# A change to a kernel

A Trainium2 kernel in Tile. Each change is traced through the code before it is run; then its result is given, and at the end why.

## The inputs

The reference program's inputs, by name, type and shape:

~~~text
L0_attn_hidden_states: float32 [2, 512, 512]
L0_attn_Wq: float32 [512, 4096]
L0_attn_bq: float32 [4096]
L0_attn_Wk: float32 [512, 4096]
L0_attn_bk: float32 [4096]
L0_attn_Wv: float32 [512, 4096]
L0_attn_bv: float32 [4096]
L0_attn_Wo: float32 [4096, 512]
L0_attn_bo: float32 [512]
L0_attn_gq: float32 [4096]
L0_attn_gk: float32 [4096]
L0_ffn_W_base: float32 [512, 512]
L0_ffn_b_base: float32 [512]
L0_ffn_W_gate: float32 [8, 512]
L0_ffn_W_thr: float32 [1, 512]
L0_ffn_b_thr: float32 [1]
L0_ffn_A: float32 [8, 16, 512]
L0_ffn_B: float32 [8, 512, 16]
~~~

## The kernel

This version passes the check below.

~~~python
from contextlib import ExitStack
import concourse.bass as bass
import concourse.tile as tile
from concourse import mybir
from concourse.bass import ts
from concourse.bass_isa import ReduceOp
from concourse.masks import make_identity
from concourse._compat import with_exitstack
F32 = mybir.dt.float32
AF = mybir.ActivationFunctionType
ALU = mybir.AluOpType
AX = mybir.AxisListType
P = 128
S = 512
D = 512
H = 32
INNER = H * P
NT = S // P
NK = D // P
GH = 4
E, R = 8, 16
ET = mybir.EngineType
IN_ORDER = {ET.PE, ET.DVE, ET.Activation, ET.Pool}
LN_EPS = 1e-5
RMS_EPS = 1e-6
@with_exitstack
def kernel_body(ctx: ExitStack, tc: tile.TileContext, x, wq, wk, wv, wo, vecs, rows, wbase, gates, bexp, out):
    nc = tc.nc
    B = x.shape[0]
    N = H * B
    const = ctx.enter_context(tc.tile_pool(name="const", bufs=1))
    xpool = ctx.enter_context(tc.tile_pool(name="xpool", bufs=B * NT))
    npool = ctx.enter_context(tc.tile_pool(name="npool", bufs=B * NK))
    vpool = ctx.enter_context(tc.tile_pool(name="vpool", bufs=2 * B * NT))
    qpool = ctx.enter_context(tc.tile_pool(name="qpool", bufs=5))
    kpool = ctx.enter_context(tc.tile_pool(name="kpool", bufs=5))
    opool = ctx.enter_context(tc.tile_pool(name="opool", bufs=GH * B + 10))
    spool = ctx.enter_context(tc.tile_pool(name="spool", bufs=3))
    tmp = ctx.enter_context(tc.tile_pool(name="tmp", bufs=6))
    wpool = ctx.enter_context(tc.tile_pool(name="wpool", bufs=4))
    small = ctx.enter_context(tc.tile_pool(name="small", bufs=4))
    psum = ctx.enter_context(tc.tile_pool(name="psum", bufs=4, space=bass.MemoryType.PSUM))
    dram = ctx.enter_context(tc.tile_pool(name="dram", bufs=1, space=bass.MemoryType.DRAM))
    def tt(name):
        return tmp.tile([P, 512], F32, tag="tmp", name=name)
    def wide(name):
        return spool.tile([P, NT, 512], F32, tag="wide", name=name)
    def pt(name, tag):
        return psum.tile([P, 512], F32, tag=tag, name=name)
    def load_x(b, t, name):
        xt = xpool.tile([P, D], F32, tag="x", name=f"{name}{b}_{t}")
        nc.sync.dma_start(out=xt, in_=x[b, ts(t, P), :])
        return xt
    def load_w(src, name):
        w = wpool.tile([P, 4, 512], F32, tag="w", name=name)
        nc.sync.dma_start(out=w, in_=src.rearrange("(c p) f -> p c f", p=P))
        return w
    xs = [[load_x(b, t, "x") for t in range(NT)] for b in range(B)]
    wq0 = load_w(wq[:, ts(0, GH * P)], "w_q0")
    ident = const.tile([P, P], F32, tag="ident", name="ident")
    make_identity(nc, ident)
    ones = const.tile([P, P], F32, tag="ones", name="ones")
    nc.gpsimd.memset(ones, 1.0)
    epst = const.tile([P, 3], F32, tag="epst", name="epst")
    nc.gpsimd.memset(epst[:, 0:1], LN_EPS)
    nc.gpsimd.memset(epst[:, 1:2], RMS_EPS)
    nc.gpsimd.memset(epst[:, 2:3], P * RMS_EPS)
    vec = const.tile([P, 5, H], F32, tag="vec", name="vec")
    nc.sync.dma_start(out=vec, in_=vecs)
    bq, bk, bv = (vec[:, i, :] for i in range(3))
    row = const.tile([P, 2 * D + 1], F32, tag="row", name="row")
    nc.sync.dma_start(out=row, in_=rows.partition_broadcast(P))
    bo_b, bbase_b, bthr = row[:, 0:D], row[:, D : 2 * D], row[:, 2 * D : 2 * D + 1]
    gate_sb = const.tile([P, NK, E * R + E + 1], F32, tag="gate", name="gate_sb")
    nc.sync.dma_start(out=gate_sb, in_=gates.rearrange("(c p) f -> p c f", p=P))
    bexp_sb = const.tile([P, D], F32, tag="bexp", name="bexp_sb")
    nc.sync.dma_start(out=bexp_sb, in_=bexp)
    def normed(pairs, name):
        waiting = []
        def scale():
            i, dst, src, mv, rs = waiting.pop(0)
            nc.vector.reciprocal(rs, rs)
            shift = small.tile([P, 1], F32, tag="shift", name=f"shift_{name}_{i}")
            nc.vector.scalar_tensor_tensor(shift, mv[:, 0:1], -1.0, rs, ALU.mult, ALU.mult)
            nc.scalar.activation(dst, src, AF.Identity, bias=shift, scale=rs)
            return i
        for i, (dst, src) in enumerate(pairs):
            st = small.tile([P, 6], F32, tag="st", name=f"st_{name}_{i}")
            mv = small.tile([P, 2], F32, tag="mv", name=f"mv_{name}_{i}")
            nc.vector.bn_stats(st, src)
            nc.vector.bn_aggr(mv, st)
            rs = small.tile([P, 1], F32, tag="rs", name=f"rs_{name}_{i}")
            nc.scalar.activation(rs, mv[:, 1:2], AF.Sqrt, bias=epst[:, 0:1], scale=1.0)
            waiting.append((i, dst, src, mv, rs))
            if i > 0:
                yield scale()
        yield scale()
    def norm_transposed(tiles, name, tag):
        n = wide(f"n_{name}")
        pss = [pt(f"nt_{name}_{c}", tag) for c in range(NK)]
        for i in normed([(n[:, i, :], t) for i, t in enumerate(tiles)], name):
            for c in range(NK):
                nc.tensor.transpose(pss[c][:, ts(i, P)], n[:, i, ts(c, P)], ident)
        outs = []
        for c in range(NK):
            o = npool.tile([P, 512], F32, tag="nT", name=f"nT_{name}_{c}")
            if c % 2 == 0:
                nc.vector.tensor_copy(o, pss[c])
            else:
                nc.scalar.copy(o, pss[c])
            outs.append(o)
        return outs
    def project(xTs, w_src, bias, name, pool, keep, accs, first=None):
        for g in range(H // GH):
            w = first if g == 0 and first is not None else load_w(w_src[:, ts(g, GH * P)], f"w_{name}{g}")
            turns = [(j, b) for j in range(GH) for b in range(B)]
            if first is not None and g == 0:
                turns.sort(key=lambda turn: turn[1])
            for j, b in turns:
                h = g * GH + j
                if b == len(xTs):
                    xTs.append(norm_transposed(xs[b], f"a{b}", "aux"))
                ps = pt(f"ps_{name}{b}_{h}", "ps")
                for c in range(NK):
                    nc.tensor.matmul(ps, w[:, c, ts(j, P)], xTs[b][c], start=(c == 0), stop=(c == NK - 1))
                o = pool.tile([P, 512], F32, tag=name, name=f"{name}{b}_{h}")
                nc.vector.tensor_scalar(o, ps, bias[:, h : h + 1], None, ALU.add)
                nc.sync.dma_start(out=keep[b, h], in_=o)
                if h == 0:
                    nc.scalar.activation(accs[b], o, AF.Square)
                else:
                    sq = tt(f"sq_{name}{b}_{h}")
                    nc.scalar.activation(sq, o, AF.Square)
                    nc.gpsimd.tensor_tensor(accs[b], accs[b], sq, ALU.add)
                yield h, b
    def attention():
        xTs = [norm_transposed(xs[0], "a0", "aux")]
        gqk = const.tile([P, H], F32, tag="gqk", name="gqk")
        nc.vector.tensor_tensor(gqk, vec[:, 3, :], vec[:, 4, :], ALU.mult)
        same = const.tile([P, 4, 32], F32, tag="same", name="same")
        for i in range(4):
            rows32 = slice(32 * i, 32 * i + 32)
            for j in range(4):
                nc.vector.tensor_copy(same[rows32, j, :], ident[rows32, rows32])
        rqs = [const.tile([P, 512], F32, tag=f"rq{b}", name=f"rq{b}") for b in range(B)]
        rks = [const.tile([P, NT], F32, tag=f"rk{b}", name=f"rk{b}") for b in range(B)]
        keptq = dram.tile([B, H, P, 512], F32, tag="q", name="keptq")
        keptk = dram.tile([B, H, P, 512], F32, tag="k", name="keptk")
        accq = [xpool.tile([P, 512], F32, tag="x", name=f"accq{b}") for b in range(B)]
        acck = [xpool.tile([P, 512], F32, tag="x", name=f"acck{b}") for b in range(B)]
        for _ in project(xTs, wq, bq, "q", qpool, keptq, accq, wq0):
            pass
        for turn in project(xTs, wk, bk, "k", kpool, keptk, acck):
            if turn == (1, 0):
                for b in range(B):
                    ssq = pt(f"ssq{b}", "aux")
                    nc.tensor.matmul(ssq, ones, accq[b], start=True, stop=True)
                    nc.scalar.activation(rqs[b], ssq, AF.Sqrt, bias=epst[:, 1:2], scale=1.0 / INNER)
                    nc.vector.reciprocal(rqs[b], rqs[b])
        def key_scales(b):
            ssk = pt(f"ssk{b}", "aux")
            for t in range(NT):
                nc.tensor.matmul(ssk[:, t : t + 1], acck[b][:, ts(t, P)], ones[:, 0:1], start=True, stop=True)
            nc.scalar.activation(rks[b], ssk[:, 0:NT], AF.Sqrt, bias=epst[:, 2:3], scale=float(P) / INNER)
            nc.vector.reciprocal(rks[b], rks[b])
        vs, wvs, wos = {}, {}, {}
        def load_wv(g):
            if g < H // GH:
                wvs[g] = load_w(wv[:, ts(g, GH * P)], f"wv{g}")
        def load_wo(g):
            wos[g] = load_w(wo[ts(g, GH * P), :], f"wo{g}")
        def values(g, n):
            b, t = divmod(n, NT)
            ps = pt(f"psv{b}_{g}_{t}", "aux")
            for c in range(NK):
                nc.tensor.matmul(ps, xTs[b][c][:, ts(t, P)], wvs[g][:, c, :], start=(c == 0), stop=(c == NK - 1))
            v = vpool.tile([P, 512], F32, tag="v", name=f"v{b}_{g}_{t}")
            nc.scalar.copy(v, ps)
            vs[b, g, t] = v
        qs, kk = {}, {}
        def fetch(i):
            h, b = divmod(i, B)
            k = kpool.tile([P, 512], F32, tag="k", name=f"kh{b}_{h}")
            nc.sync.dma_start(out=k, in_=keptk[b, h])
            q = qpool.tile([P, 512], F32, tag="q", name=f"qh{b}_{h}")
            nc.sync.dma_start(out=q, in_=keptq[b, h])
            qs[i], kk[i] = q, k
        def scaled(i):
            h, b = divmod(i, B)
            nc.vector.scalar_tensor_tensor(qs[i], qs[i], gqk[:, h : h + 1], rqs[b], ALU.mult, ALU.mult)
        ss, ms = {}, {}
        def scores(i):
            h, b = divmod(i, B)
            s = wide(f"s{b}_{h}")
            for k in range(NT):
                ps = pt(f"pss{b}_{h}_{k}", "ps")
                nc.tensor.matmul(ps, kk[i][:, ts(k, P)], qs[i], start=True, stop=True)
                nc.scalar.activation(s[:, k, :], ps, AF.Copy, scale=rks[b][:, k : k + 1])
            m = tt(f"m{b}_{h}")
            nc.vector.tensor_tensor(m, s[:, 0, :], s[:, 1, :], ALU.max)
            nc.vector.tensor_tensor(m, m, s[:, 2, :], ALU.max)
            nc.vector.tensor_tensor(m, m, s[:, 3, :], ALU.max)
            top = tt(f"top{b}_{h}")
            nc.gpsimd.partition_all_reduce(top, m, P, ReduceOp.max)
            ss[i], ms[i] = s, top
        def sums(i):
            s = ss[i]
            d = tt(f"d{i}")
            nc.vector.tensor_tensor(d, s[:, 0, :], s[:, 1, :], ALU.add)
            nc.vector.tensor_tensor(d, d, s[:, 2, :], ALU.add)
            nc.vector.tensor_tensor(d, d, s[:, 3, :], ALU.add)
            return d
        def turned(i, d):
            dT = tt(f"dT{i}")
            nc.vector.transpose(dT, d)
            part = small.tile([P, 16], F32, tag="part", name=f"part{i}")
            nc.vector.tensor_reduce(part, dT.rearrange("p (j r) -> p j r", r=32), AX.X, ALU.add)
            return part
        def reciprocals(i, part):
            psd = pt(f"psd{i}", "aux")
            nc.tensor.matmul(psd[:, 0:16], same.rearrange("p i c -> p (i c)"), part, start=True, stop=True)
            inv = small.tile([P, 16], F32, tag="inv", name=f"inv{i}")
            nc.vector.reciprocal(inv, psd[:, 0:16])
            r = tt(f"r{i}")
            nc.vector.transpose(
                r.rearrange("p (j c) -> p j c", c=32), inv.unsqueeze(2).to_broadcast([P, 16, 32])
            )
            return r
        def exponentials(i):
            s, top = ss[i], ms[i]
            nc.vector.tensor_tensor(s, s, top.unsqueeze(1).to_broadcast([P, NT, 512]), ALU.subtract)
            nc.scalar.activation(s, s, AF.Exp)
        os = {}
        def weighted(i):
            h, b = divmod(i, B)
            g, j = divmod(h, GH)
            po = pt(f"o{b}_{h}", "ps")
            for k in range(NT):
                nc.tensor.matmul(po, vs[b, g, k][:, ts(j, P)], ss[i][:, k, :], start=(k == 0), stop=(k == NT - 1))
            return po
        def divided(i, po, r):
            h, b = divmod(i, B)
            o = opool.tile([P, 512], F32, tag="o", name=f"oh{b}_{h}")
            nc.vector.tensor_tensor(o, po, r, ALU.mult)
            nc.scalar.activation(o, o, AF.Identity, bias=bv[:, h : h + 1], scale=1.0)
            os[b, h] = o
        ys = [xpool.tile([P, 512], F32, tag="x", name=f"y{n}") for n in range(B * NT)]
        def outward(g, n):
            b, t = divmod(n, NT)
            ps = pt(f"psy{b}_{g}_{t}", "aux")
            for j in range(GH):
                o = os[b, g * GH + j]
                nc.tensor.matmul(ps, o[:, ts(t, P)], wos[g][:, j, :], start=(j == 0), stop=(j == GH - 1))
            return lambda: nc.vector.tensor_tensor(ys[n], ps, bo_b if g == 0 else ys[n], ALU.add)
        G = GH * B
        NG = H // GH
        v_tasks = {i: [] for i in range(N)}
        for k in range(NT):
            v_tasks[k // 2].append((0, NT + k))
        for k in range(G):
            v_tasks[2 + k * 6 // G].append((1, k))
        for i in range(G, N - G):
            v_tasks[i].append((i // G + 1, i % G))
        o_tasks = {i: [] for i in range(N)}
        early = G * (NG - 2) * 7 // 8
        for k in range(G * (NG - 1)):
            i = G + k * 8 // 7 if k < early else N - G + (k - early) * G // (G * (NG - 1) - early)
            o_tasks[i].append((k // G, k % G))
        load_wv(0)
        load_wv(1)
        for i in range(3):
            fetch(i)
        for i in range(2):
            scaled(i)
        for n in range(NT):
            if n >= 2:
                key_scales(n - 2)
            values(0, n)
        scores(0)
        exponentials(0)
        for i in range(N):
            g, n = divmod(i, G)
            if i + 3 < N:
                fetch(i + 3)
            if i + 2 < N:
                scaled(i + 2)
            if n == 4:
                load_wo(g)
                load_wv(g + 2)
            d = sums(i)
            if i + 1 < N:
                scores(i + 1)
            adds = [outward(*task) for task in o_tasks[i]]
            for task in v_tasks[i]:
                values(*task)
            part = turned(i, d)
            if i + 1 < N:
                exponentials(i + 1)
            for add in adds:
                add()
            po = weighted(i)
            divided(i, po, reciprocals(i, part))
        again = [[kpool.tile([P, 512], F32, tag="k", name=f"xr{b}_{t}") for t in range(NT)] for b in range(B)]
        for b in range(B):
            for t in range(NT):
                nc.sync.dma_start(out=again[b][t], in_=x[b, ts(t, P), :])
        wb = load_w(wbase, "wb")
        adds = [outward(NG - 1, n) for n in range(NT)]
        for add in adds:
            add()
        adds = [outward(NG - 1, NT + n) for n in range(NT)]
        for b in range(B):
            x2 = ys[b * NT : (b + 1) * NT]
            for _ in residual(again[b], x2, f"r{b}"):
                pass
            if b == 0:
                first = ffn(0, x2, wb)
                next(first)
                for add in adds:
                    add()
                next(first)
            else:
                second = ffn(1, x2, wb)
                next(second)
                next(first)
                next(second)
                next(second)
                for _ in first:
                    pass
                for _ in second:
                    pass
    def residual(xts, ys, name):
        for i in normed([(y, y) for y in ys], name):
            nc.vector.tensor_tensor(ys[i], ys[i], xts[i], ALU.add)
            yield i
    def ffn(b, xs, w):
        xT = norm_transposed(xs, f"f{b}", "ps" if b == 0 else "aux")
        yield
        hs = tmp.tile([P, NT, E * R + E + 1], F32, tag="hs", name=f"hs{b}", bufs=1)
        for t in range(NT):
            ps = pt(f"hg{b}_{t}", "aux")
            for c in range(NK):
                nc.tensor.matmul(
                    ps[:, 0 : E * R + E + 1], xT[c][:, ts(t, P)], gate_sb[:, c, :], start=(c == 0), stop=(c == NK - 1)
                )
            nc.scalar.copy(hs[:, t, :], ps[:, 0 : E * R + E + 1])
        pss = []
        for t in range(NT):
            ps = pt(f"f{b}_{t}", "ps")
            for c in range(NK):
                nc.tensor.matmul(ps, xT[c][:, ts(t, P)], w[:, c, :], start=(c == 0), stop=False)
            pss.append(ps)
        yield
        def sm(name, n=NT):
            return small.tile([P, n], F32, tag=name, name=f"{name}{b}", bufs=1)
        def per_token(v):
            return v.unsqueeze(2).to_broadcast([P, NT, E])
        gl = hs[:, :, E * R : E * R + E]
        mx = sm("gmx")
        nc.vector.tensor_reduce(mx, gl, AX.X, ALU.max)
        ew = small.tile([P, NT, E], F32, tag="ew", name=f"ew{b}", bufs=1)
        nc.vector.tensor_tensor(ew, gl, per_token(mx), ALU.subtract)
        nc.scalar.activation(ew, ew, AF.Exp)
        thr = sm("thr")
        nc.scalar.activation(thr, hs[:, :, E * R + E], AF.Sigmoid, bias=bthr, scale=1.0)
        nc.vector.tensor_scalar(thr, thr, 1.0 / 8.0, None, ALU.mult)
        se = sm("gse")
        nc.vector.tensor_reduce(se, ew, AX.X, ALU.add)
        nc.vector.reciprocal(se, se)
        nc.vector.tensor_tensor(ew, ew, per_token(se), ALU.mult)
        nc.vector.tensor_tensor(ew, ew, per_token(thr), ALU.subtract)
        nc.vector.tensor_scalar(ew, ew, 0.0, None, ALU.max)
        ws = sm("gws")
        nc.vector.tensor_reduce(ws, ew, AX.X, ALU.add)
        iz = sm("giz")
        nc.vector.tensor_scalar(iz, ws, 0.0, None, ALU.is_equal)
        nc.vector.tensor_tensor(ws, ws, iz, ALU.add)
        nc.vector.reciprocal(ws, ws)
        nc.vector.tensor_scalar(ws, ws, 2.0, None, ALU.mult)
        nc.vector.tensor_tensor(ew, ew, per_token(ws), ALU.mult)
        pst = pt(f"hT{b}", "aux")
        for t in range(NT):
            hw = tt(f"hw{b}_{t}")
            nc.vector.tensor_tensor(
                hw[:, 0 : E * R].rearrange("p (e r) -> p e r", r=R),
                hs[:, t, 0 : E * R].rearrange("p (e r) -> p e r", r=R),
                ew[:, t, :].unsqueeze(2).to_broadcast([P, E, R]),
                ALU.mult,
            )
            nc.tensor.transpose(pst[:, ts(t, P)], hw[:, 0:P], ident)
        hT = tt(f"hwT{b}")
        nc.scalar.copy(hT, pst)
        zs = []
        for t in range(NT):
            nc.tensor.matmul(pss[t], hT[:, ts(t, P)], bexp_sb, start=False, stop=True)
            z = vpool.tile([P, 512], F32, tag="v", name=f"z{b}_{t}")
            nc.vector.tensor_tensor(z, pss[t], bbase_b, ALU.add)
            zs.append(z)
        yield
        for t in residual(xs, zs, f"z{b}"):
            nc.sync.dma_start(out=out[b, ts(t, P), :], in_=zs[t])
    with tc.manual_schedule(engines=IN_ORDER):
        attention()
def kernel(
    L0_attn_hidden_states, L0_attn_Wq, L0_attn_bq, L0_attn_Wk, L0_attn_bk, L0_attn_Wv, L0_attn_bv, L0_attn_Wo,
    L0_attn_bo, L0_attn_gq, L0_attn_gk, L0_ffn_W_base, L0_ffn_b_base, L0_ffn_W_gate, L0_ffn_W_thr, L0_ffn_b_thr,
    L0_ffn_A, L0_ffn_B,
):
    import numpy as np
    import concourse.bacc as bacc
    from concourse.bass_utils import run_bass_kernel_spmd
    head_vectors = [L0_attn_bq, L0_attn_bk, L0_attn_bv, L0_attn_gq, L0_attn_gk]
    arrays = {
        "x": L0_attn_hidden_states,
        "wq": L0_attn_Wq,
        "wk": L0_attn_Wk,
        "wv": L0_attn_Wv,
        "wo": L0_attn_Wo,
        "vecs": np.stack([np.asarray(v).reshape(H, P).T for v in head_vectors], axis=1),
        "rows": np.concatenate([np.asarray(v).reshape(-1) for v in (L0_attn_bo, L0_ffn_b_base, L0_ffn_b_thr)]),
        "wbase": np.asarray(L0_ffn_W_base).T,
        "gates": np.concatenate(
            [np.asarray(L0_ffn_A).reshape(E * R, D), np.asarray(L0_ffn_W_gate), np.asarray(L0_ffn_W_thr)], axis=0
        ).T,
        "bexp": np.asarray(L0_ffn_B).transpose(0, 2, 1).reshape(E * R, D),
    }
    arrays = {f"in_{k}": np.ascontiguousarray(v) for k, v in arrays.items()}
    shape = arrays["in_x"].shape
    nc = bacc.Bacc("TRN2", target_bir_lowering=False, num_devices=1)
    args = [nc.dram_tensor(k, v.shape, mybir.dt.from_np(v.dtype), kind="ExternalInput").ap() for k, v in arrays.items()]
    args.append(nc.dram_tensor("out", shape, F32, kind="ExternalOutput").ap())
    with tile.TileContext(nc) as tc:
        kernel_body(tc, *args)
    r = run_bass_kernel_spmd(nc, [arrays], core_ids=[0])
    return r.results[0]["out"]
~~~

## The check

Each version is built for the chip and then run in the instruction-level simulator with its race detector on. The run must end, and the outputs must be finite and agree with the reference within bounds. A version can fail by a data race, a semaphore race, a deadlock, NaN or inf, wrong values, a read of memory that it has not written, or a refusal by the build. The simulator fills memory that was never written with NaN and refuses most reads of bytes that still belong to an earlier tile. Tile gives a tile its slot at its first write; tiles of one tag take their slots in the order in which the code first writes them, while other ready work may be reordered; a deadlock over slots is found when the kernel is built. The race detector takes semaphore waits and drains, with what follows from them, as order. Queue order serves between TensorE's matmuls and transposes, except in the row-tile case below; on another engine it does not order a compute instruction's write after an earlier compute instruction's read, whatever the distance. It also counts as data races, when nothing orders them, two engines on one PSUM bank and 32-partition quadrant, reads included; two matmuls from different row tiles of one tiling mode into one bank and quadrant; and two Pool instructions in which different Q7 cores both read or both write the same 16 partitions, the cores being counted from each operand's start partition. A wait on an engine's compute instruction covers its earlier compute instructions. Most reads of SBUF or PSUM bytes last written under another tensor's name are refused, padding included.

## Change 1, to the kernel above

~~~diff
--- before.py
+++ after.py
@@ -45,7 +45,11 @@
         return tmp.tile([P, 512], F32, tag="tmp", name=name)
     def wide(name):
         return spool.tile([P, NT, 512], F32, tag="wide", name=name)
-    def pt(name, tag):
+    turn_of = [0]
+    def pt(name, tag=None):
+        if tag is None:
+            tag = ("ps", "aux")[turn_of[0] % 2]
+            turn_of[0] += 1
         return psum.tile([P, 512], F32, tag=tag, name=name)
     def load_x(b, t, name):
         xt = xpool.tile([P, D], F32, tag="x", name=f"{name}{b}_{t}")
@@ -71,6 +75,7 @@
     row = const.tile([P, 2 * D + 1], F32, tag="row", name="row")
     nc.sync.dma_start(out=row, in_=rows.partition_broadcast(P))
     bo_b, bbase_b, bthr = row[:, 0:D], row[:, D : 2 * D], row[:, 2 * D : 2 * D + 1]
+    nbthr = const.tile([P, 1], F32, tag="nbthr", name="nbthr")
     gate_sb = const.tile([P, NK, E * R + E + 1], F32, tag="gate", name="gate_sb")
     nc.sync.dma_start(out=gate_sb, in_=gates.rearrange("(c p) f -> p c f", p=P))
     bexp_sb = const.tile([P, D], F32, tag="bexp", name="bexp_sb")
@@ -120,7 +125,7 @@
                 h = g * GH + j
                 if b == len(xTs):
                     xTs.append(norm_transposed(xs[b], f"a{b}", "aux"))
-                ps = pt(f"ps_{name}{b}_{h}", "ps")
+                ps = pt(f"ps_{name}{b}_{h}")
                 for c in range(NK):
                     nc.tensor.matmul(ps, w[:, c, ts(j, P)], xTs[b][c], start=(c == 0), stop=(c == NK - 1))
                 o = pool.tile([P, 512], F32, tag=name, name=f"{name}{b}_{h}")
@@ -135,6 +140,7 @@
                 yield h, b
     def attention():
         xTs = [norm_transposed(xs[0], "a0", "aux")]
+        nc.vector.tensor_scalar(nbthr, bthr, -1.0, None, ALU.mult)
         gqk = const.tile([P, H], F32, tag="gqk", name="gqk")
         nc.vector.tensor_tensor(gqk, vec[:, 3, :], vec[:, 4, :], ALU.mult)
         same = const.tile([P, 4, 32], F32, tag="same", name="same")
@@ -153,12 +159,12 @@
         for turn in project(xTs, wk, bk, "k", kpool, keptk, acck):
             if turn == (1, 0):
                 for b in range(B):
-                    ssq = pt(f"ssq{b}", "aux")
+                    ssq = pt(f"ssq{b}")
                     nc.tensor.matmul(ssq, ones, accq[b], start=True, stop=True)
                     nc.scalar.activation(rqs[b], ssq, AF.Sqrt, bias=epst[:, 1:2], scale=1.0 / INNER)
                     nc.vector.reciprocal(rqs[b], rqs[b])
         def key_scales(b):
-            ssk = pt(f"ssk{b}", "aux")
+            ssk = pt(f"ssk{b}")
             for t in range(NT):
                 nc.tensor.matmul(ssk[:, t : t + 1], acck[b][:, ts(t, P)], ones[:, 0:1], start=True, stop=True)
             nc.scalar.activation(rks[b], ssk[:, 0:NT], AF.Sqrt, bias=epst[:, 2:3], scale=float(P) / INNER)
@@ -171,7 +177,7 @@
             wos[g] = load_w(wo[ts(g, GH * P), :], f"wo{g}")
         def values(g, n):
             b, t = divmod(n, NT)
-            ps = pt(f"psv{b}_{g}_{t}", "aux")
+            ps = pt(f"psv{b}_{g}_{t}")
             for c in range(NK):
                 nc.tensor.matmul(ps, xTs[b][c][:, ts(t, P)], wvs[g][:, c, :], start=(c == 0), stop=(c == NK - 1))
             v = vpool.tile([P, 512], F32, tag="v", name=f"v{b}_{g}_{t}")
@@ -193,7 +199,7 @@
             h, b = divmod(i, B)
             s = wide(f"s{b}_{h}")
             for k in range(NT):
-                ps = pt(f"pss{b}_{h}_{k}", "ps")
+                ps = pt(f"pss{b}_{h}_{k}")
                 nc.tensor.matmul(ps, kk[i][:, ts(k, P)], qs[i], start=True, stop=True)
                 nc.scalar.activation(s[:, k, :], ps, AF.Copy, scale=rks[b][:, k : k + 1])
             m = tt(f"m{b}_{h}")
@@ -217,7 +223,7 @@
             nc.vector.tensor_reduce(part, dT.rearrange("p (j r) -> p j r", r=32), AX.X, ALU.add)
             return part
         def reciprocals(i, part):
-            psd = pt(f"psd{i}", "aux")
+            psd = pt(f"psd{i}")
             nc.tensor.matmul(psd[:, 0:16], same.rearrange("p i c -> p (i c)"), part, start=True, stop=True)
             inv = small.tile([P, 16], F32, tag="inv", name=f"inv{i}")
             nc.vector.reciprocal(inv, psd[:, 0:16])
@@ -234,7 +240,7 @@
         def weighted(i):
             h, b = divmod(i, B)
             g, j = divmod(h, GH)
-            po = pt(f"o{b}_{h}", "ps")
+            po = pt(f"o{b}_{h}")
             for k in range(NT):
                 nc.tensor.matmul(po, vs[b, g, k][:, ts(j, P)], ss[i][:, k, :], start=(k == 0), stop=(k == NT - 1))
             return po
@@ -245,9 +251,9 @@
             nc.scalar.activation(o, o, AF.Identity, bias=bv[:, h : h + 1], scale=1.0)
             os[b, h] = o
         ys = [xpool.tile([P, 512], F32, tag="x", name=f"y{n}") for n in range(B * NT)]
-        def outward(g, n):
+        def outward(g, n, tag=None):
             b, t = divmod(n, NT)
-            ps = pt(f"psy{b}_{g}_{t}", "aux")
+            ps = pt(f"psy{b}_{g}_{t}", tag)
             for j in range(GH):
                 o = os[b, g * GH + j]
                 nc.tensor.matmul(ps, o[:, ts(t, P)], wos[g][:, j, :], start=(j == 0), stop=(j == GH - 1))
@@ -305,13 +311,13 @@
             for t in range(NT):
                 nc.sync.dma_start(out=again[b][t], in_=x[b, ts(t, P), :])
         wb = load_w(wbase, "wb")
-        adds = [outward(NG - 1, n) for n in range(NT)]
+        adds = [outward(NG - 1, n, "ps") for n in range(NT)]
         for add in adds:
             add()
-        adds = [outward(NG - 1, NT + n) for n in range(NT)]
+        adds = [outward(NG - 1, NT + n, "aux") for n in range(NT)]
         for b in range(B):
             x2 = ys[b * NT : (b + 1) * NT]
-            for _ in residual(again[b], x2, f"r{b}"):
+            for _ in residual(again[b], x2, f"r{b}", nc.gpsimd):
                 pass
             if b == 0:
                 first = ffn(0, x2, wb)
@@ -321,17 +327,15 @@
                 next(first)
             else:
                 second = ffn(1, x2, wb)
-                next(second)
-                next(first)
-                next(second)
-                next(second)
+                for part in (second, first, first, second, second):
+                    next(part)
                 for _ in first:
                     pass
                 for _ in second:
                     pass
-    def residual(xts, ys, name):
+    def residual(xts, ys, name, engine=nc.vector):
         for i in normed([(y, y) for y in ys], name):
-            nc.vector.tensor_tensor(ys[i], ys[i], xts[i], ALU.add)
+            engine.tensor_tensor(ys[i], ys[i], xts[i], ALU.add)
             yield i
     def ffn(b, xs, w):
         xT = norm_transposed(xs, f"f{b}", "ps" if b == 0 else "aux")
@@ -362,8 +366,9 @@
         nc.vector.tensor_tensor(ew, gl, per_token(mx), ALU.subtract)
         nc.scalar.activation(ew, ew, AF.Exp)
         thr = sm("thr")
-        nc.scalar.activation(thr, hs[:, :, E * R + E], AF.Sigmoid, bias=bthr, scale=1.0)
-        nc.vector.tensor_scalar(thr, thr, 1.0 / 8.0, None, ALU.mult)
+        nc.scalar.activation(thr, hs[:, :, E * R + E], AF.Exp, bias=nbthr, scale=-1.0)
+        nc.vector.tensor_scalar(thr, thr, 8.0, 8.0, ALU.mult, ALU.add)
+        nc.vector.reciprocal(thr, thr)
         se = sm("gse")
         nc.vector.tensor_reduce(se, ew, AX.X, ALU.add)
         nc.vector.reciprocal(se, se)
@@ -390,6 +395,7 @@
             nc.tensor.transpose(pst[:, ts(t, P)], hw[:, 0:P], ident)
         hT = tt(f"hwT{b}")
         nc.scalar.copy(hT, pst)
+        yield
         zs = []
         for t in range(NT):
             nc.tensor.matmul(pss[t], hT[:, ts(t, P)], bexp_sb, start=False, stop=True)
~~~

### Trace

1. The diff, in order.
 - `pt` takes `tag=None` and then alternates "ps" and "aux" (4 banks each).
 - `nbthr` is a new const tile [P, 1].
 - `project`, `ssq`, `ssk`, `values`, `scores`, `psd` and `po` lose their fixed tag.
 - `nbthr` is written by VectorE after `norm_transposed(xs[0], ...)`.
 - `outward` takes a tag; the tail passes "ps" for n = 0..3 and "aux" for n = 4..7.
 - The first `residual` of each batch adds on GpSimd.
 - The generator steps become second, first, first, second, second.
 - `residual` gains `engine`.
 - `thr` becomes Exp, times 8 plus 8, then reciprocal.
 - `ffn` gains a yield after `hT`.

2. PSUM size. Each tile is `[P, 512]` F32, 2048 bytes, one bank. Two tags times `bufs=4` is 8 banks, as before. Two live tiles never share a bank, so changing tags cannot put two engines on one live bank.

3. Can the alternation deadlock over slots, with PE, DVE, Activation and Pool in order? A hazard needs four tiles of one tag whose releasing reads are written after a fifth tile's first write. The constants are B = 2, G = 8, NG = 8, N = 64.
 - In `project` the reader `nc.vector.tensor_scalar(o, ps, ...)` follows its matmuls at once, so no tile is held across another.
 - When b = 1 first appears (after four turns of b = 0), `norm_transposed(xs[1], "a1", "aux")` needs four aux banks. The earlier aux tiles are `nt_a0_*` and two project tiles, and all their readers stand earlier in the code. It closes.
 - `ssq`, `ssk`, `values` and `scores` have their ScalarE reader directly after them.

4. The main loop holds `outward` tiles until `add()` and holds `po` across `psd`. How many `outward` tiles are open at once? `early` = 8·6·7//8 = 42.
 - k = 0 gives i = 8 and k = 41 gives i = 54, one task per trip at most.
 - k = 42..55 gives i = 56 + (k − 42)·8//14, at most two per trip.
 - Consecutive `outward` calls alternate, so one bank of each tag is held at most.
 - The `values` tasks behind them number two at most (i = 0, 1, 2, 5) and are read by `nc.scalar.copy(v, ps)` right away.
 - The adds sit on DVE behind `turned` and the subtract of `exponentials(i + 1)`. Those need `sums`, the Pool maximum and `scores(i + 1)`, all written earlier.
 - `weighted` comes after the adds. `po` and `psd` take different tags, and the DVE reads of `psd` precede the read of `po`.
 No cycle appears for i = 0, a middle trip or i = 63.

5. The tail slots.
 - `outward(NG - 1, n, "ps")` fills four ps banks, and the adds follow at once.
 - `outward(NG - 1, NT + n, "aux")` fills four aux banks, held past `next(first)`.
 - That step runs `norm_transposed` for b = 0 with tag "ps", so it needs only ps banks, already released by the first adds. The held adds come next.
 - The second step uses `hg0_*` on aux (copied by ScalarE) and `f0_*` on ps, four banks held until the `z0` adds.
 - Batch 1 then transposes into aux, behind `hg0` copies already written.

6. The generators have yields after the transposes, after the `pss` matmuls, after `hT`, and after `zs`.
 - `first` has consumed two; `second` advances to its first yield, whose aux tiles are copied out inside that step.
 - `first` then reaches yields three and four: `hT0` takes an aux slot, and the `z0` adds release the ps banks.
 - `second` next writes `hg1` and `f1`, whose ps slots were released by those adds, then stops after `hT1`.
 - `for _ in first` finishes the output, and `for _ in second` does `zs`, the fourth yield and its residual.
 No `next` runs past an end. The `f1` banks stay open over `first`'s residual, which allocates no PSUM.

7. Single-buffer tiles: could `hs`, `thr` or `ew` of batch 1 be needed before batch 0 is finished with them? The readers of `hs0` and `ew0` end at the `hw0_3` multiply, before `first`'s third yield, and `hs1` is written after both `next(first)`. In `tmp`, `hwT1` waits across a residual that uses only `small` tiles. It closes there.

8. The GpSimd add is `engine.tensor_tensor(ys[i], ys[i], xts[i], ALU.add)`, fp32 in SBUF, partitions 0..127 for all operands. GpSimd cannot touch PSUM, and no operand is there. Each Q7 core keeps its own 16 partitions, so consecutive adds do not cross cores. The ScalarE write before and the `bn_stats` read after are on other engines, where Tile places the semaphores. The `again` tiles are eight in five "k" slots; the last three need the releases of `again[0][0..2]`, which batch 0's Pool adds give without needing batch 1.
 The default `engine=nc.vector` is bound after `nc = tc.nc`, so the final residual stays on VectorE.

9. `nbthr` is written by `nc.vector.tensor_scalar(nbthr, bthr, -1.0, None, ALU.mult)` from `row`, which the `rows` DMA filled, and first read in `ffn` as a [P, 1] bias. The order is write, then read, under the same name.

10. Space, since the pools are nearly full. In bytes per partition: x 16384, n 16384, v 32768, q and k 20480, o 36864, wide 24576, tmp 12288 plus `hs` about 2208, w 32768, small about 1312, const about 14880. That is about 210912. The new tile adds 32 with padding, 210944 against about 212,800 (the Trainium skill gives about 208 KiB usable per partition). It fits by about 2 KiB.

11. The arithmetic: exp(−h − b)·8 + 8, inverted, is 1/(8(1 + e^{−(h+b)})), which is sigmoid(h + b)/8, the old value. The input `hs[:, :, E * R + E]` is [P, 4], as is `thr`. The Exp would overflow only for h + b below about −88. On normalised inputs that is remote, though the weights are not printed. The two immediates of the `tensor_scalar` form one mult-add.

12. Accumulation bits: does `f1`, left open with `stop=False`, suffer from another `start`? A `first_mm` clears bits only in its own 2 KiB bank, as the Trainium skill's PSUM page states, and each open tile has its own bank. The closing `start=False` matmul therefore adds as intended.

13. Weighing. No race, unwritten read or illegal operand was found. The riskiest new access is PSUM slot reuse under alternating tags with deferred `outward` adds; it is closed by at most two open `outward` tiles per trip and, in the tail, by the explicit "ps" then "aux" tags matching `norm_transposed`'s "ps" for batch 0. The remaining doubt is a builder rule on slots not visible in the code. The forecast is a pass.

Verdict before the run: it passes the check (chance of passing: 90 in 100).

### Result

The version passed the check.

## Why change 1 passed

A near version deadlocked:

~~~text
DeadlockException: Deadlock detected!
Tile nt_f0_2_5758 (needed by I-5778, InstMatmult from kernel.py::108) is waiting for a slot of tag 'ps' of pool 'psum' (bufs=4); all of that tag's slots are held by nt_f0_0_5756, nt_f0_1_5757, psy1_7_0_5691, psy1_7_2_5701.
If the tiles on a line above must be live at the same time, raise bufs= for their tag or give some of them another tag.
  line 438, in kernel: with tile.TileContext(nc) as tc:
~~~

From that version to this one:

~~~diff
--- before.py
+++ after.py
@@ -252,7 +252,7 @@
             os[b, h] = o
         ys = [xpool.tile([P, 512], F32, tag="x", name=f"y{n}") for n in range(B * NT)]
-        def outward(g, n):
+        def outward(g, n, tag=None):
             b, t = divmod(n, NT)
-            ps = pt(f"psy{b}_{g}_{t}")
+            ps = pt(f"psy{b}_{g}_{t}", tag)
             for j in range(GH):
                 o = os[b, g * GH + j]
@@ -312,8 +312,8 @@
                 nc.sync.dma_start(out=again[b][t], in_=x[b, ts(t, P), :])
         wb = load_w(wbase, "wb")
-        adds = [outward(NG - 1, n) for n in range(NT)]
+        adds = [outward(NG - 1, n, "ps") for n in range(NT)]
         for add in adds:
             add()
-        adds = [outward(NG - 1, NT + n) for n in range(NT)]
+        adds = [outward(NG - 1, NT + n, "aux") for n in range(NT)]
         for b in range(B):
             x2 = ys[b * NT : (b + 1) * NT]
~~~

The place most likely to break is the tail. `adds = [outward(NG - 1, NT + n, "aux") for n in range(NT)]` leaves four PSUM tiles unread until `add()`, and those adds are written only after `next(first)`. That step runs `norm_transposed` with "ps" for b = 0, which opens four tiles, `pss = [pt(f"nt_{name}_{c}", tag) for c in range(NK)]`, and copies none out until all its transposes are written. Four plus four equals the eight banks, and `norm_transposed` takes all four of its own from "ps", so the split here must be exactly one tag each.

The explicit "aux" keeps it exact: the four ps slots were filled by the first `outward` tiles, whose adds follow at once.

In the near version `pt(f"psy{b}_{g}_{t}")` alternated. The message shows `psy1_7_0` and `psy1_7_2` holding two ps slots, with `nt_f0_0` and `nt_f0_1` in the other two; `nt_f0_2` waits. The held tiles are read by adds that stand on VectorE behind the `nt_f0` copies, which need the transposes, so neither side can move.

The deciding rule, `bufs=4` slots per tag freed by the last reader, is in the code and the message. The explicit tags on the first four `outward` tiles are not tested separately; that variant is not run.

On a chip. No chip run of this version is shown, and a pass in the simulator leaves that open.

The trace in hindsight. Step 5 decided it: it set the four held aux tiles against batch 0's ps transposes. Step 4's counts hold: `early` = 42, one `outward` task per trip up to i = 54, two at most from 56.

Step 10's small "about 1312" already includes the padding to 32 bytes that its last line applies to `nbthr`. With four buffers, `shift`, `st`, `mv`, `rs` at 32 and `part`, `inv` at 64 make 1024; the single-buffer `ew` is 128 and five [P, 4] tiles 160, so 1312 does stand as padded. 

The pass settles the slot doubt left in step 13 and the space fit in step 10. Step 11 rests partly on unprinted weights.

To carry over. When PSUM tags are made to alternate, list the tiles whose readers are deferred past a later group that opens a whole tag's slots, and check that those held tiles lie in the other tag.
